# A change to a kernel

A Trainium2 kernel in Tile for eight cores. Each change is traced through the code before it is run; then its result is given, and at the end why.

## The inputs

From the reference program:

~~~python
kernel_name = 'mk_xattn_ffn_d1_seqx_r8_bc0f2d'
~~~

The reference program's inputs, by name, type and shape, before any split over the cores:

~~~text
x: bfloat16 [16, 128, 256]
ctx_2048: bfloat16 [16, 128, 256]
L0_xattn_time_decay: bfloat16 [256]
L0_xattn_time_first: bfloat16 [256]
L0_ffn_gate_w: bfloat16 [704, 256]
L0_ffn_up_w: bfloat16 [704, 256]
L0_ffn_down_w: bfloat16 [256, 704]
L0_ffn_gate_s: bfloat16 [704]
L0_ffn_up_s: bfloat16 [704]
L0_ffn_down_s: bfloat16 [256]
~~~

## The kernel

This version passes the check below.

~~~python
import concourse.bass as bass
import concourse.tile as tile
from concourse import mybir
from concourse.libnrt import (
    PhysicalAddress,
    get_dma_mask_from_physical,
    logical_to_physical_core_id,
)
BF = mybir.dt.bfloat16
F32 = mybir.dt.float32
ACTF = mybir.ActivationFunctionType
ALU = mybir.AluOpType
ET = mybir.EngineType
EPS = 1e-5
NS = 88
CN = [120, 120, 116, 116, 116, 116]
CO = [0, 120, 240, 356, 472, 588]
GROUPS = [[1, 2, 3], [4, 5, 6, 7]]
def input_shard_spec():
    s = ("core_a", "core_b", "hbm")
    return {
        "x": (s, None, None),
        "ctx_2048": (s, None, None),
        "L0_ffn_gate_w": (s, None),
        "L0_ffn_up_w": (s, None),
        "L0_ffn_down_w": (s, None),
        "L0_ffn_gate_s": (s,),
        "L0_ffn_up_s": (s,),
        "L0_ffn_down_s": (s,),
    }
def kernel(tc, ins, outs):
    nc = tc.nc
    x, ctx = ins["x"], ins["ctx_2048"]
    td, tf = ins["L0_xattn_time_decay"], ins["L0_xattn_time_first"]
    gw, uw, dw = ins["L0_ffn_gate_w"], ins["L0_ffn_up_w"], ins["L0_ffn_down_w"]
    gs, us, ds = ins["L0_ffn_gate_s"], ins["L0_ffn_up_s"], ins["L0_ffn_down_s"]
    out = outs[0]
    ve, sc, gp, pe, sy = nc.vector, nc.scalar, nc.gpsimd, nc.tensor, nc.sync
    B2 = range(2)
    with (
        tc.sbuf_pool(name="sb", bufs=1) as sb,
        tc.psum_pool(name="ps", bufs=1) as ps,
        tc.manual_schedule(engines={ET.PE, ET.DVE, ET.Activation, ET.SP, ET.Pool}),
    ):
        def T(shape, dt, name):
            return sb.tile(shape, dt, name=name)
        xt = [T([128, 256], BF, f"xt{b}") for b in B2]
        ct = T([128, 2, 256], BF, "ct")
        gun = T([NS, 2, 256], BF, "gun")
        dn = T([32, 708], BF, "dn")
        tdc, tdr, tfr = T([128, 2], BF, "tdc"), T([1, 256], BF, "tdr"), T([1, 256], BF, "tfr")
        gst, ust, dst_ = T([NS, 1], BF, "gst"), T([NS, 1], BF, "ust"), T([32, 1], BF, "dst")
        mineG, mineD = T([128, 4, NS], BF, "mineG"), T([120, 6 * 32], BF, "mineD")
        allG, allD = T([128, 4, 8, NS], BF, "allG"), T([120, 8, 6 * 32], BF, "allD")
        every = [T([128, 7, 256], BF, f"every{b}") for b in B2]
        mine = [T([128, 256], BF, f"mine{b}") for b in B2]
        I2, negI = T([128, 2, 128], BF, "I2"), T([128, 128], BF, "negI")
        I = I2[:, 0, :]
        I1 = I2[:, 1, :]
        sc.preload_act_table_set("natural_log_exp_and_others")
        sy.dma_start(out=xt[0][:], in_=x[0])
        sc.dma_start(out=tdr[:], in_=td[:].rearrange("(a c) -> a c", a=1))
        sy.dma_start(out=xt[1][:], in_=x[1])
        sc.dma_start(out=tdc[:], in_=td[:].rearrange("(a p) -> p a", p=128))
        sy.dma_start(out=ct[:], in_=ctx[:, :, :].rearrange("b p c -> p b c"))
        sy.dma_start(out=tfr[:], in_=tf[:].rearrange("(a c) -> a c", a=1))
        sy.dma_start(out=gun[:, 0, :], in_=gw[:, :])
        sy.dma_start(out=gun[:, 1, :], in_=uw[:, :])
        sy.dma_start(out=dn[:, 0:704], in_=dw[:, :])
        Z = T([128, 512], BF, "Z")
        ve.memset(Z[:], 0.0)
        ve.memset(I2[:], 0.0)
        ve.memset(negI[:], 0.0)
        gp.affine_select(out=I2[:], in_=I2[:], compare_op=ALU.not_equal, fill=1.0, base=0,
                         pattern=[[0, 2], [-1, 128]], channel_multiplier=1)
        gp.affine_select(out=negI[:], in_=negI[:], compare_op=ALU.not_equal, fill=-1.0, base=0,
                         pattern=[[-1, 128]], channel_multiplier=1)
        gp.dma_start(out=gst[:], in_=gs[:].rearrange("(p a) -> p a", a=1))
        gp.dma_start(out=ust[:], in_=us[:].rearrange("(p a) -> p a", a=1))
        gp.dma_start(out=dst_[:], in_=ds[:].rearrange("(p a) -> p a", a=1))
        epst = T([128, 1], F32, "epst")
        nhalf = T([128, 1], F32, "nhalf")
        ve.memset(epst[:], EPS)
        ve.memset(nhalf[:], -0.5)
        one, none = T([1, 128], BF, "one"), T([1, 128], BF, "none")
        ve.memset(one[:], 1.0)
        ve.memset(none[:], -1.0)
        At = [T([128, 2, 129], BF, f"At{b}") for b in B2]
        Bt = [T([128, 2, 129], BF, f"Bt{b}") for b in B2]
        Gv = [T([128, 2, 129], BF, f"Gv{b}") for b in B2]
        FG = [T([128, 2, 2, 129], F32, f"FG{b}") for b in B2]
        Pt = [T([128, 2, 129], BF, f"Pt{b}") for b in B2]
        Et = [T([128, 2, 128], BF, f"Et{b}") for b in B2]
        for b in B2:
            ve.memset(FG[b][:, :, :, 0:1], 0.0)
            ve.memset(Gv[b][:, :, 0:1], 0.0)
            ve.memset(Pt[b][:, :, 0:1], 0.0)
            ve.memset(Et[b][:, :, 0:1], 1.0)
        ve.memset(dn[:, 704:708], 0.0)
        wdec = T([128, 2], F32, "wdec")
        er, eh, el = T([1, 256], F32, "er"), T([1, 256], BF, "eh"), T([1, 256], BF, "el")
        with tc.collective(replica_groups=[list(range(8))],
                           shared_outs=[allG[:], allD[:], every[0][:], every[1][:]],
                           sems=3 + len(GROUPS)) as cc:
            stt = {}
            def stats(src, nm):
                st, mv = T([128, 6], F32, f"st{nm}"), T([128, 2], F32, f"mv{nm}")
                ve.bn_stats(out=st[:], in_=src)
                ve.bn_aggr(out=mv[:], in_=st[:])
                stt[nm] = mv
            def rstd_act(nm):
                rs, mv = T([128, 1], F32, f"rs{nm}"), stt[nm]
                sc.activation(rs[:], mv[:, 1:2], ACTF.Ln, bias=epst[:, 0:1])
                sc.activation(rs[:], rs[:], ACTF.Exp, scale=-0.5)
                stt[nm + "r"] = rs
            def rstd_pool(nm):
                rs, mv = T([128, 1], F32, f"rs{nm}"), stt[nm]
                ve.tensor_scalar(out=rs[:], in0=mv[:, 1:2], scalar1=EPS, scalar2=None, op0=ALU.add)
                gp.tensor_tensor(out=rs[:], in0=rs[:], in1=nhalf[:], op=ALU.pow)
                stt[nm + "r"] = rs
            def norm(src, dst, nm):
                ve.tensor_scalar(out=dst, in0=src, scalar1=stt[nm][:, 0:1], scalar2=stt[nm + "r"][:, 0:1],
                                 op0=ALU.subtract, op1=ALU.mult)
            def mm(o, l, r, start=False):
                pe.matmul(o, lhsT=l, rhs=r, start=start, stop=True, skip_group_check=True)
            kt = [T([128, 256], BF, f"kt{b}") for b in B2]
            vT = T([128, 2, 2, 128], BF, "vT")
            def bank(name, tag, shape=(128, 2, 2, 128), dt=F32):
                return ps.tile(list(shape), dt, name=name, tag=tag, bufs=1)
            names = []
            def busy(n, name="p5", w=256):
                t = bank(f"busy{len(names)}", name, (128, 512))
                names.append(t)
                for _ in range(n):
                    mm(t[:, 0:w], Z[:, 0:128], Z[:, 0:w], start=True)
            busy(7, "p3", 512)
            X0 = [bank("X00", "p0", (128, 2, 128)), bank("X01", "p1", (128, 2, 128))]
            X1 = bank("X1", "p3")
            XF = [X0, [X1[:, 0], X1[:, 1]]]
            XE = [bank("XE0", "p2"), bank("XE1", "p4")]
            def kT(b):
                for c in B2:
                    mm(XF[b][c][:, 1, :], kt[b][:, c * 128:(c + 1) * 128], I, start=(b == 0 or c == 0))
                for c in B2:
                    mm(XE[b][:, 0, c, :], kt[b][:, c * 128:(c + 1) * 128], I, start=(c == 0))
            def wF(b, c):
                s = slice(c * 128, (c + 1) * 128)
                mm(XF[b][c][:, 0, :], eh[:, s], none[:])
                mm(XF[b][c][:, 0, :], el[:, s], none[:])
            def uE(b):
                for c in B2:
                    mm(XE[b][:, 0, c, :], tfr[:, c * 128:(c + 1) * 128], one[:])
            def vTr():
                vps = bank("vps", "p5", (128, 2, 2, 128), BF)
                for b in B2:
                    for c in B2:
                        pe.transpose(vps[:, b, c, :], ct[:, b, c * 128:(c + 1) * 128], I)
                return vps
            def scanP(b, c):
                ve.tensor_tensor_scan(Pt[b][:, c, 1:129], wdec[:, c:c + 1].to_broadcast([128, 128]),
                                      XF[b][c][:, 1, :], -1e38, ALU.add, ALU.max)
            def diffs(b, c):
                mm(XF[b][c][:, 0, :], I, Pt[b][:, c, 0:128])
                mm(XF[b][c][:, :, :], negI[:], Pt[b][:, c:c + 1, 1:129].to_broadcast([128, 2, 128]))
            def diffE(b):
                mm(XE[b][:, 0], negI[:], Pt[b][:, :, 0:128])
            Ev = [T([128, 2, 128], BF, f"Ev{b}") for b in B2]
            N = [T([128, 2, 128], BF, f"N{b}") for b in B2]
            LD = [T([128, 2, 128], F32, f"LD{b}") for b in B2]
            R = [T([128, 2, 128], BF, f"R{b}") for b in B2]
            yT = [T([128, 2, 128], BF, f"yT{b}") for b in B2]
            def expFG(b, c):
                sc.activation(FG[b][:, :, c, 1:129], XF[b][c][:, :, :], ACTF.Exp)
            def expE(b):
                sc.activation(Et[b][:, :, 1:128], XE[b][:, 0, :, 1:128], ACTF.Exp)
            def gv(b, c):
                gp.tensor_mul(out=Gv[b][:, c, 1:129], in0=FG[b][:, 1, c, 1:129], in1=vT[:, b, c, :])
            def ev(b):
                gp.tensor_mul(out=Ev[b][:], in0=Et[b][:], in1=vT[:, b])
            def flat(ap):
                return ap.rearrange("p c t -> p (c t)")
            def scan(dst, d1, b):
                ve.tensor_tensor_scan(flat(dst[b][:]), flat(FG[b][:, 0]), flat(d1), 0.0, ALU.mult, ALU.add)
            def scanc(dst, d1, b, c):
                ve.tensor_tensor_scan(dst[b][:, c], FG[b][:, 0, c], d1[:, c], 0.0, ALU.mult, ALU.add)
            def emin(b):
                ve.tensor_scalar(out=Et[b][:], in0=Et[b][:], scalar1=float(2.0 ** 60), scalar2=None, op0=ALU.min)
            def den(b):
                mm(XE[b][:, 1], I, Et[b][:])
                mm(XE[b][:, 1], I, Bt[b][:, :, 0:128])
            def recip(b):
                sc.activation(LD[b][:], XE[b][:, 1], ACTF.Ln)
                sc.activation(R[b][:], LD[b][:], ACTF.Exp, scale=-1.0)
            def num(b):
                ve.tensor_tensor(out=N[b][:], in0=At[b][:, :, 0:128], in1=Ev[b][:], op=ALU.add)
            def yy(b):
                ve.tensor_tensor(out=yT[b][:], in0=N[b][:], in1=R[b][:], op=ALU.mult)
            gps, dps = bank("gps", "p6", (128, 4, NS)), bank("dps", "p7", (128, 6, 32))
            ht = [T([128, 256], BF, f"ht{b}") for b in B2]
            hT = T([128, 2, 2, 128], BF, "hT")
            hd = T([128, 6, 2, 128], BF, "hd")
            acc = []
            def resid(b):
                acc.append(bank(f"acc{b}", f"p{6 + b}", (128, 256)))
                mm(acc[b][:], I, xt[b][:], start=True)
            def addy(b):
                for c in B2:
                    mm(acc[b][:, c * 128:(c + 1) * 128], yT[b][:, c, :], I)
            def hTr(b):
                hp = bank(f"hp{b}", "p5", (128, 2, 128), BF)
                for c in B2:
                    pe.transpose(hp[:, c, :], ht[b][:, c * 128:(c + 1) * 128], I)
                return hp
            gflat = allG[:].rearrange("p g r k -> p g (r k)")
            gut = {}
            def gate_up(b, p):
                n = CN[2 * p]
                gu = bank(f"gu{b}{p}", f"p{(3 * b + p) % 5}")
                gut[b, p] = gu
                first = True
                for q in B2:
                    for jj in B2:
                        o = CO[2 * p + jj]
                        for c in B2:
                            mm(gu[0:n, q, jj, :], gflat[:, 2 * q + c, o:o + n], hT[:, b, c, :], start=first)
                            first = False
            def silu(b, p):
                n = CN[2 * p]
                sg = sb.tile([128, 2, 128], BF, name="sg", bufs=3)
                sc.activation(sg[0:n], gut[b, p][0:n, 0], ACTF.Silu)
                ve.tensor_tensor(out=hd[0:n, 2 * p:2 * p + 2, b, :], in0=gut[b, p][0:n, 1], in1=sg[0:n], op=ALU.mult)
            def down(b, p):
                for jj in B2:
                    j = 2 * p + jj
                    n = CN[j]
                    mm(acc[b][:], hd[0:n, j, b, :], allD[0:n, :, j * 32:j * 32 + 32])
            stats(xt[0][:], "a0")
            sc.activation(er[:], tdr[:], ACTF.Exp)
            rstd_act("a0")
            sc.activation(eh[:], tdr[:], ACTF.Exp)
            sc.activation(wdec[:], tdc[:], ACTF.Exp)
            gp.tensor_scalar(out=wdec[:], in0=wdec[:], scalar1=-1.0, scalar2=None, op0=ALU.mult)
            gp.tensor_sub(out=el[:], in0=er[:], in1=eh[:])
            norm(xt[0][:], kt[0][:], "a0")
            stats(xt[1][:], "a1")
            rstd_act("a1")
            kT(0)
            uE(0)
            vps = vTr()
            sc.copy(out=vT[:, 0], in_=vps[:, 0])
            sc.copy(out=vT[:, 1], in_=vps[:, 1])
            scanP(0, 0)
            scanP(0, 1)
            norm(xt[1][:], kt[1][:], "a1")
            for c in B2:
                wF(0, c)
                diffs(0, c)
            diffE(0)
            dg = T([NS, 2, NS], BF, "dg")
            dd = T([32, 32], BF, "dd")
            for q, s in enumerate((gst, ust)):
                gp.tensor_mul(out=dg[:, q, :], in0=I[0:NS, 0:NS], in1=s[:].to_broadcast([NS, NS]))
            gp.tensor_mul(out=dd[:], in0=I[0:32, 0:32], in1=dst_[:].to_broadcast([32, 32]))
            kT(1)
            uE(1)
            expFG(0, 0)
            expFG(0, 1)
            expE(0)
            gv(0, 0)
            gv(0, 1)
            for q in B2:
                for c in B2:
                    mm(gps[:, 2 * q + c, :], gun[:, q, c * 128:(c + 1) * 128], dg[:, q, :], start=(q + c == 0))
            for j in range(6):
                mm(dps[0:120, j, :], dn[:, CO[j]:CO[j] + 120], dd[:], start=(j == 0))
            sc.copy(out=mineG[:], in_=gps[:])
            gi = cc.remote_dma_broadcast_einops(allG[:], mineG[:], remote_sem=cc.sems[0], repeat="R p g k -> S p g R k")
            scanc(Bt, FG[0][:, 1], 0, 0)
            scanP(1, 0)
            scanc(Bt, FG[0][:, 1], 0, 1)
            scanP(1, 1)
            emin(0)
            ev(0)
            busy(4)
            for c in B2:
                wF(1, c)
            for c in B2:
                diffs(1, c)
            diffE(1)
            den(0)
            sc.copy(out=mineD[:], in_=dps[0:120].rearrange("p j d -> p (j d)"))
            expFG(1, 0)
            expFG(1, 1)
            expE(1)
            recip(0)
            gv(1, 0)
            gv(1, 1)
            di = cc.remote_dma_broadcast_einops(allD[:], mineD[:], remote_sem=cc.sems[1], repeat="R p f -> S p R f")
            resid(0)
            resid(1)
            busy(4)
            scan(At, Gv[0][:], 0)
            num(0)
            emin(1)
            ev(1)
            scan(Bt, FG[1][:, 1], 1)
            den(1)
            busy(2)
            yy(0)
            addy(0)
            busy(8)
            recip(1)
            scan(At, Gv[1][:], 1)
            stats(acc[0][:], "b0")
            rstd_act("b0")
            sc.preload_act_table_set("silu_and_others")
            num(1)
            yy(1)
            addy(1)
            busy(3)
            norm(acc[0][:], ht[0][:], "b0")
            hp = hTr(0)
            stats(acc[1][:], "b1")
            rstd_pool("b1")
            ve.tensor_copy(out=hT[:, 0], in_=hp[:])
            busy(5, "p4")
            cc.wait_inc(cc.sems[0], gi, acquire=[allG[:]])
            cc.wait_inc(cc.sems[1], di, acquire=[allD[:]])
            gate_up(0, 0)
            norm(acc[1][:], ht[1][:], "b1")
            silu(0, 0)
            gate_up(0, 1)
            hp = hTr(1)
            ve.tensor_copy(out=hT[:, 1], in_=hp[:])
            gate_up(0, 2)
            silu(0, 1)
            gate_up(1, 0)
            silu(0, 2)
            down(0, 0)
            down(0, 1)
            gate_up(1, 1)
            silu(1, 0)
            down(0, 2)
            gate_up(1, 2)
            silu(1, 1)
            sc.copy(out=mine[0][:], in_=acc[0][:])
            down(1, 0)
            silu(1, 2)
            down(1, 1)
            down(1, 2)
            ve.tensor_copy(out=mine[1][:], in_=acc[1][:])
            ov = out[:, :, :].rearrange("(r b) p c -> b p r c", b=2)
            for arm in tc.SwitchCoreId([ET.Pool, ET.SP], n=256):
                r = arm.logical % 8
                tgt = logical_to_physical_core_id(arm.logical - r, arm.node_id_4, trn_type="TRN2")
                pa = PhysicalAddress.from_phys(tgt, node_id=arm.node_id_4)
                if r == 0:
                    sy.dma_start(out=ov[0][:, 0:1, :], in_=mine[0][:].rearrange("p (a c) -> p a c", a=1))
                    cc.wait_inc(cc.sems[2], 8 * 7, acquire=[every[0][:]])
                    sy.dma_start(out=ov[0][:, 1:8, :], in_=every[0][:])
                    sy.dma_start(out=ov[1][:, 0:1, :], in_=mine[1][:].rearrange("p (a c) -> p a c", a=1))
                    for i, g in enumerate(GROUPS):
                        s, e = g[0] - 1, g[-1]
                        cc.wait_inc(cc.sems[3 + i], 8 * len(g), acquire=[every[1][:, s:e]])
                        sy.dma_start(out=ov[1][:, s + 1:e + 1, :], in_=every[1][:, s:e, :])
                    continue
                avail = get_dma_mask_from_physical(arm.pa.phys, tgt)
                engs = [e for e in range(16) if avail >> e & 1]
                mask = sum(1 << e for e in engs[:8])
                for b in B2:
                    sem = cc.sems[2] if b == 0 else cc.sems[3 + [r in g for g in GROUPS].index(True)]
                    cc.remote_dma(every[b][:, r - 1, :], mine[b][:], remote_sem=sem,
                                  pid=pa.pnc, routing_id=pa.rid, dma_engine_mask=mask)
~~~

## The check

Each version is built for the chip and then run in the instruction-level simulator with its race detector on. The run must end, and the outputs must be finite and agree with the reference within bounds. A version can fail by a data race, a semaphore race, a deadlock, NaN or inf, wrong values, a read of memory that it has not written, or a refusal by the build. The simulator fills memory that was never written with NaN and refuses most reads of bytes that still belong to an earlier tile. Tile gives a tile its slot at its first write; tiles of one tag take their slots in the order in which the code first writes them, while other ready work may be reordered; a deadlock over slots is found when the kernel is built.

## Change 1, to the kernel above

~~~diff
--- before.py
+++ after.py
@@ -15,7 +15,6 @@
 NS = 88
 CN = [120, 120, 116, 116, 116, 116]
 CO = [0, 120, 240, 356, 472, 588]
-GROUPS = [[1, 2, 3], [4, 5, 6, 7]]
 def input_shard_spec():
     s = ("core_a", "core_b", "hbm")
     return {
@@ -52,28 +51,26 @@
         gst, ust, dst_ = T([NS, 1], BF, "gst"), T([NS, 1], BF, "ust"), T([32, 1], BF, "dst")
         mineG, mineD = T([128, 4, NS], BF, "mineG"), T([120, 6 * 32], BF, "mineD")
         allG, allD = T([128, 4, 8, NS], BF, "allG"), T([120, 8, 6 * 32], BF, "allD")
-        every = [T([128, 7, 256], BF, f"every{b}") for b in B2]
+        every = [T([128, 8, 256], BF, f"every{b}") for b in B2]
         mine = [T([128, 256], BF, f"mine{b}") for b in B2]
-        I2, negI = T([128, 2, 128], BF, "I2"), T([128, 128], BF, "negI")
-        I = I2[:, 0, :]
-        I1 = I2[:, 1, :]
+        I, negI = T([128, 128], BF, "I")[:], T([128, 128], BF, "negI")[:]
         sc.preload_act_table_set("natural_log_exp_and_others")
         sy.dma_start(out=xt[0][:], in_=x[0])
         sc.dma_start(out=tdr[:], in_=td[:].rearrange("(a c) -> a c", a=1))
         sy.dma_start(out=xt[1][:], in_=x[1])
         sc.dma_start(out=tdc[:], in_=td[:].rearrange("(a p) -> p a", p=128))
+        sy.dma_start(out=tfr[:], in_=tf[:].rearrange("(a c) -> a c", a=1))
         sy.dma_start(out=ct[:], in_=ctx[:, :, :].rearrange("b p c -> p b c"))
-        sy.dma_start(out=tfr[:], in_=tf[:].rearrange("(a c) -> a c", a=1))
         sy.dma_start(out=gun[:, 0, :], in_=gw[:, :])
         sy.dma_start(out=gun[:, 1, :], in_=uw[:, :])
         sy.dma_start(out=dn[:, 0:704], in_=dw[:, :])
         Z = T([128, 512], BF, "Z")
         ve.memset(Z[:], 0.0)
-        ve.memset(I2[:], 0.0)
-        ve.memset(negI[:], 0.0)
-        gp.affine_select(out=I2[:], in_=I2[:], compare_op=ALU.not_equal, fill=1.0, base=0,
-                         pattern=[[0, 2], [-1, 128]], channel_multiplier=1)
-        gp.affine_select(out=negI[:], in_=negI[:], compare_op=ALU.not_equal, fill=-1.0, base=0,
+        ve.memset(I, 0.0)
+        ve.memset(negI, 0.0)
+        gp.affine_select(out=I, in_=I, compare_op=ALU.not_equal, fill=1.0, base=0,
+                         pattern=[[-1, 128]], channel_multiplier=1)
+        gp.affine_select(out=negI, in_=negI, compare_op=ALU.not_equal, fill=-1.0, base=0,
                          pattern=[[-1, 128]], channel_multiplier=1)
         gp.dma_start(out=gst[:], in_=gs[:].rearrange("(p a) -> p a", a=1))
         gp.dma_start(out=ust[:], in_=us[:].rearrange("(p a) -> p a", a=1))
@@ -101,7 +98,7 @@
         er, eh, el = T([1, 256], F32, "er"), T([1, 256], BF, "eh"), T([1, 256], BF, "el")
         with tc.collective(replica_groups=[list(range(8))],
                            shared_outs=[allG[:], allD[:], every[0][:], every[1][:]],
-                           sems=3 + len(GROUPS)) as cc:
+                           sems=5) as cc:
             stt = {}
             def stats(src, nm):
                 st, mv = T([128, 6], F32, f"st{nm}"), T([128, 2], F32, f"mv{nm}")
@@ -134,45 +131,43 @@
                 for _ in range(n):
                     mm(t[:, 0:w], Z[:, 0:128], Z[:, 0:w], start=True)
             busy(7, "p3", 512)
-            X0 = [bank("X00", "p0", (128, 2, 128)), bank("X01", "p1", (128, 2, 128))]
-            X1 = bank("X1", "p3")
-            XF = [X0, [X1[:, 0], X1[:, 1]]]
+            XF = [[bank(f"X{b}{c}", t, (128, 2, 128)) for c, t in enumerate(ts)]
+                  for b, ts in enumerate((("p0", "p1"), ("p3", "p6")))]
             XE = [bank("XE0", "p2"), bank("XE1", "p4")]
-            def kT(b):
-                for c in B2:
-                    mm(XF[b][c][:, 1, :], kt[b][:, c * 128:(c + 1) * 128], I, start=(b == 0 or c == 0))
-                for c in B2:
-                    mm(XE[b][:, 0, c, :], kt[b][:, c * 128:(c + 1) * 128], I, start=(c == 0))
-            def wF(b, c):
-                s = slice(c * 128, (c + 1) * 128)
-                mm(XF[b][c][:, 0, :], eh[:, s], none[:])
-                mm(XF[b][c][:, 0, :], el[:, s], none[:])
-            def uE(b):
-                for c in B2:
-                    mm(XE[b][:, 0, c, :], tfr[:, c * 128:(c + 1) * 128], one[:])
-            def vTr():
-                vps = bank("vps", "p5", (128, 2, 2, 128), BF)
-                for b in B2:
-                    for c in B2:
-                        pe.transpose(vps[:, b, c, :], ct[:, b, c * 128:(c + 1) * 128], I)
+            gps, dps = bank("gps", "p0", (128, 4, NS)), bank("dps", "p1", (128, 6, 32))
+            def kTw(b):
+                for c in B2:
+                    s = slice(c * 128, (c + 1) * 128)
+                    mm(XF[b][c][:, 1, :], kt[b][:, s], negI, start=True)
+                    mm(XF[b][c][:, 0, :], eh[:, s], one[:])
+                    mm(XF[b][c][:, 0, :], el[:, s], one[:])
+            def kTu(b):
+                for c in B2:
+                    s = slice(c * 128, (c + 1) * 128)
+                    mm(XE[b][:, 0, c, :], kt[b][:, s], negI, start=(c == 0))
+                    mm(XE[b][:, 0, c, :], tfr[:, s], none[:])
+            def vTr(b):
+                vps = bank(f"vps{b}", "p5", (128, 2, 128), BF)
+                for c in B2:
+                    pe.transpose(vps[:, c, :], ct[:, b, c * 128:(c + 1) * 128], I)
                 return vps
             def scanP(b, c):
                 ve.tensor_tensor_scan(Pt[b][:, c, 1:129], wdec[:, c:c + 1].to_broadcast([128, 128]),
-                                      XF[b][c][:, 1, :], -1e38, ALU.add, ALU.max)
+                                      XF[b][c][:, 1, :], 1e38, ALU.add, ALU.min)
             def diffs(b, c):
                 mm(XF[b][c][:, 0, :], I, Pt[b][:, c, 0:128])
-                mm(XF[b][c][:, :, :], negI[:], Pt[b][:, c:c + 1, 1:129].to_broadcast([128, 2, 128]))
+                mm(XF[b][c][:, :, :], negI, Pt[b][:, c:c + 1, 1:129].to_broadcast([128, 2, 128]))
             def diffE(b):
-                mm(XE[b][:, 0], negI[:], Pt[b][:, :, 0:128])
+                mm(XE[b][:, 0], negI, Pt[b][:, :, 0:128])
             Ev = [T([128, 2, 128], BF, f"Ev{b}") for b in B2]
             N = [T([128, 2, 128], BF, f"N{b}") for b in B2]
             LD = [T([128, 2, 128], F32, f"LD{b}") for b in B2]
             R = [T([128, 2, 128], BF, f"R{b}") for b in B2]
             yT = [T([128, 2, 128], BF, f"yT{b}") for b in B2]
             def expFG(b, c):
-                sc.activation(FG[b][:, :, c, 1:129], XF[b][c][:, :, :], ACTF.Exp)
+                sc.activation(FG[b][:, :, c, 1:129], XF[b][c][:, :, :], ACTF.Exp, scale=-1.0)
             def expE(b):
-                sc.activation(Et[b][:, :, 1:128], XE[b][:, 0, :, 1:128], ACTF.Exp)
+                sc.activation(Et[b][:, :, 1:128], XE[b][:, 0, :, 1:128], ACTF.Exp, scale=-1.0)
             def gv(b, c):
                 gp.tensor_mul(out=Gv[b][:, c, 1:129], in0=FG[b][:, 1, c, 1:129], in1=vT[:, b, c, :])
             def ev(b):
@@ -195,7 +190,6 @@
                 ve.tensor_tensor(out=N[b][:], in0=At[b][:, :, 0:128], in1=Ev[b][:], op=ALU.add)
             def yy(b):
                 ve.tensor_tensor(out=yT[b][:], in0=N[b][:], in1=R[b][:], op=ALU.mult)
-            gps, dps = bank("gps", "p6", (128, 4, NS)), bank("dps", "p7", (128, 6, 32))
             ht = [T([128, 256], BF, f"ht{b}") for b in B2]
             hT = T([128, 2, 2, 128], BF, "hT")
             hd = T([128, 6, 2, 128], BF, "hd")
@@ -207,7 +201,7 @@
                 for c in B2:
                     mm(acc[b][:, c * 128:(c + 1) * 128], yT[b][:, c, :], I)
             def hTr(b):
-                hp = bank(f"hp{b}", "p5", (128, 2, 128), BF)
+                hp = bank(f"hp{b}", "p5" if b else "p3", (128, 2, 128), BF)
                 for c in B2:
                     pe.transpose(hp[:, c, :], ht[b][:, c * 128:(c + 1) * 128], I)
                 return hp
@@ -215,7 +209,7 @@
             gut = {}
             def gate_up(b, p):
                 n = CN[2 * p]
-                gu = bank(f"gu{b}{p}", f"p{(3 * b + p) % 5}")
+                gu = bank(f"gu{b}{p}", f"p{(0, 1, 2, 4, 3, 0)[3 * b + p]}")
                 gut[b, p] = gu
                 first = True
                 for q in B2:
@@ -234,40 +228,38 @@
                     j = 2 * p + jj
                     n = CN[j]
                     mm(acc[b][:], hd[0:n, j, b, :], allD[0:n, :, j * 32:j * 32 + 32])
+            dg = T([NS, 2, NS], BF, "dg")
+            dd = T([32, 32], BF, "dd")
             stats(xt[0][:], "a0")
             sc.activation(er[:], tdr[:], ACTF.Exp)
             rstd_act("a0")
-            sc.activation(eh[:], tdr[:], ACTF.Exp)
+            ve.tensor_copy(out=eh[:], in_=er[:])
+            gp.tensor_sub(out=el[:], in0=er[:], in1=eh[:])
+            stats(xt[1][:], "a1")
             sc.activation(wdec[:], tdc[:], ACTF.Exp)
-            gp.tensor_scalar(out=wdec[:], in0=wdec[:], scalar1=-1.0, scalar2=None, op0=ALU.mult)
-            gp.tensor_sub(out=el[:], in0=er[:], in1=eh[:])
+            rstd_act("a1")
             norm(xt[0][:], kt[0][:], "a0")
-            stats(xt[1][:], "a1")
-            rstd_act("a1")
-            kT(0)
-            uE(0)
-            vps = vTr()
-            sc.copy(out=vT[:, 0], in_=vps[:, 0])
-            sc.copy(out=vT[:, 1], in_=vps[:, 1])
-            scanP(0, 0)
-            scanP(0, 1)
-            norm(xt[1][:], kt[1][:], "a1")
-            for c in B2:
-                wF(0, c)
-                diffs(0, c)
-            diffE(0)
-            dg = T([NS, 2, NS], BF, "dg")
-            dd = T([32, 32], BF, "dd")
             for q, s in enumerate((gst, ust)):
                 gp.tensor_mul(out=dg[:, q, :], in0=I[0:NS, 0:NS], in1=s[:].to_broadcast([NS, NS]))
             gp.tensor_mul(out=dd[:], in0=I[0:32, 0:32], in1=dst_[:].to_broadcast([32, 32]))
-            kT(1)
-            uE(1)
+            kTw(0)
+            scanP(0, 0)
+            scanP(0, 1)
+            kTu(0)
+            vps = vTr(0)
+            sc.copy(out=vT[:, 0], in_=vps[:])
+            norm(xt[1][:], kt[1][:], "a1")
+            diffs(0, 0)
             expFG(0, 0)
+            gv(0, 0)
+            diffs(0, 1)
             expFG(0, 1)
+            gv(0, 1)
+            diffE(0)
             expE(0)
-            gv(0, 0)
-            gv(0, 1)
+            kTw(1)
+            vps = vTr(1)
+            kTu(1)
             for q in B2:
                 for c in B2:
                     mm(gps[:, 2 * q + c, :], gun[:, q, c * 128:(c + 1) * 128], dg[:, q, :], start=(q + c == 0))
@@ -275,40 +267,38 @@
                 mm(dps[0:120, j, :], dn[:, CO[j]:CO[j] + 120], dd[:], start=(j == 0))
             sc.copy(out=mineG[:], in_=gps[:])
             gi = cc.remote_dma_broadcast_einops(allG[:], mineG[:], remote_sem=cc.sems[0], repeat="R p g k -> S p g R k")
+            sc.copy(out=vT[:, 1], in_=vps[:])
+            busy(2)
             scanc(Bt, FG[0][:, 1], 0, 0)
             scanP(1, 0)
+            diffs(1, 0)
+            expFG(1, 0)
             scanc(Bt, FG[0][:, 1], 0, 1)
             scanP(1, 1)
             emin(0)
             ev(0)
-            busy(4)
-            for c in B2:
-                wF(1, c)
-            for c in B2:
-                diffs(1, c)
+            diffs(1, 1)
+            expFG(1, 1)
+            gv(1, 0)
+            gv(1, 1)
             diffE(1)
             den(0)
+            busy(4)
+            recip(0)
+            expE(1)
             sc.copy(out=mineD[:], in_=dps[0:120].rearrange("p j d -> p (j d)"))
-            expFG(1, 0)
-            expFG(1, 1)
-            expE(1)
-            recip(0)
-            gv(1, 0)
-            gv(1, 1)
             di = cc.remote_dma_broadcast_einops(allD[:], mineD[:], remote_sem=cc.sems[1], repeat="R p f -> S p R f")
+            scan(At, Gv[0][:], 0)
+            num(0)
+            scan(Bt, FG[1][:, 1], 1)
+            yy(0)
             resid(0)
             resid(1)
-            busy(4)
-            scan(At, Gv[0][:], 0)
-            num(0)
+            addy(0)
             emin(1)
             ev(1)
-            scan(Bt, FG[1][:, 1], 1)
             den(1)
-            busy(2)
-            yy(0)
-            addy(0)
-            busy(8)
+            busy(6)
             recip(1)
             scan(At, Gv[1][:], 1)
             stats(acc[0][:], "b0")
@@ -323,13 +313,13 @@
             stats(acc[1][:], "b1")
             rstd_pool("b1")
             ve.tensor_copy(out=hT[:, 0], in_=hp[:])
-            busy(5, "p4")
+            busy(5)
             cc.wait_inc(cc.sems[0], gi, acquire=[allG[:]])
             cc.wait_inc(cc.sems[1], di, acquire=[allD[:]])
             gate_up(0, 0)
+            gate_up(0, 1)
             norm(acc[1][:], ht[1][:], "b1")
             silu(0, 0)
-            gate_up(0, 1)
             hp = hTr(1)
             ve.tensor_copy(out=hT[:, 1], in_=hp[:])
             gate_up(0, 2)
@@ -348,26 +338,32 @@
             silu(1, 2)
             down(1, 1)
             down(1, 2)
-            ve.tensor_copy(out=mine[1][:], in_=acc[1][:])
-            ov = out[:, :, :].rearrange("(r b) p c -> b p r c", b=2)
-            for arm in tc.SwitchCoreId([ET.Pool, ET.SP], n=256):
+            sc.copy(out=mine[1][:, 0:128], in_=acc[1][:, 0:128])
+            ve.tensor_copy(out=mine[1][:, 128:256], in_=acc[1][:, 128:256])
+            H = 64
+            for arm in tc.SwitchCoreId([ET.Pool], n=256):
                 r = arm.logical % 8
+                if r == 0:
+                    continue
                 tgt = logical_to_physical_core_id(arm.logical - r, arm.node_id_4, trn_type="TRN2")
                 pa = PhysicalAddress.from_phys(tgt, node_id=arm.node_id_4)
-                if r == 0:
-                    sy.dma_start(out=ov[0][:, 0:1, :], in_=mine[0][:].rearrange("p (a c) -> p a c", a=1))
-                    cc.wait_inc(cc.sems[2], 8 * 7, acquire=[every[0][:]])
-                    sy.dma_start(out=ov[0][:, 1:8, :], in_=every[0][:])
-                    sy.dma_start(out=ov[1][:, 0:1, :], in_=mine[1][:].rearrange("p (a c) -> p a c", a=1))
-                    for i, g in enumerate(GROUPS):
-                        s, e = g[0] - 1, g[-1]
-                        cc.wait_inc(cc.sems[3 + i], 8 * len(g), acquire=[every[1][:, s:e]])
-                        sy.dma_start(out=ov[1][:, s + 1:e + 1, :], in_=every[1][:, s:e, :])
-                    continue
                 avail = get_dma_mask_from_physical(arm.pa.phys, tgt)
                 engs = [e for e in range(16) if avail >> e & 1]
                 mask = sum(1 << e for e in engs[:8])
-                for b in B2:
-                    sem = cc.sems[2] if b == 0 else cc.sems[3 + [r in g for g in GROUPS].index(True)]
-                    cc.remote_dma(every[b][:, r - 1, :], mine[b][:], remote_sem=sem,
-                                  pid=pa.pnc, routing_id=pa.rid, dma_engine_mask=mask)
+                to = dict(pid=pa.pnc, routing_id=pa.rid, dma_engine_mask=mask)
+                cc.remote_dma(every[0][:, r, :], mine[0][:], remote_sem=cc.sems[2], **to)
+                cc.remote_dma(every[1][0:H, r, :], mine[1][0:H, :], remote_sem=cc.sems[3], **to)
+            bi = cc.remote_dma_broadcast_einops(every[1][H:128], mine[1][H:128, :], remote_sem=cc.sems[4],
+                                                repeat="R p f -> S p R f")
+            ov = out[:, :, :].rearrange("(r b) p c -> b p r c", b=2)
+            for arm in tc.SwitchCoreId([ET.Pool, ET.SP], n=256):
+                if arm.logical % 8:
+                    continue
+                sy.dma_start(out=ov[0][:, 0:1, :], in_=mine[0][:].rearrange("p (a c) -> p a c", a=1))
+                cc.wait_inc(cc.sems[2], 8 * 7, acquire=[every[0][:]])
+                sy.dma_start(out=ov[0][:, 1:8, :], in_=every[0][:, 1:8, :])
+                sy.dma_start(out=ov[1][0:H, 0:1, :], in_=mine[1][0:H, :].rearrange("p (a c) -> p a c", a=1))
+                cc.wait_inc(cc.sems[3], 8 * 7, acquire=[every[1][0:H]])
+                sy.dma_start(out=ov[1][0:H, 1:8, :], in_=every[1][0:H, 1:8, :])
+                cc.wait_inc(cc.sems[4], bi, acquire=[every[1][H:128]])
+                sy.dma_start(out=ov[1][H:128], in_=every[1][H:128])
~~~

### Trace

1. The diff in order, without judgement.
- `GROUPS` goes. `every` grows from 7 to 8 slots. `I2` and the tile `negI` become APs `I` and `negI`. The `tfr` load moves ahead of `ct`. `sems=5`.
- `XF[1]` is split into X10 (p3) and X11 (p6). `gps` and `dps` move from p6/p7 to p0/p1.
- `kT/wF/uE` become `kTw/kTu` with signs flipped. `scanP` uses min, and the exps take `scale=-1.0`. `vps` is made once per batch.
- `hp0` moves to p3, and the `gu` tags become (0,1,2,4,3,0). `eh` is a DVE copy, and the negation of `wdec` goes.
- The main sequence is reordered and the `busy` counts change.
- The tail splits `mine[1]` over ACT and DVE. It sends batch 1 as a 64-partition direct DMA plus a broadcast of the upper half, with two core switches.

2. Names. `I` is already an AP, so `I[0:NS, 0:NS]` and the transposes slice or pass it directly. `I1` has no remaining user. `none[:]` and `one[:]` are still tile accesses. Both identities are zeroed by DVE and filled by `affine_select` on Pool before use. No name is left undefined.

3. Do the signs agree? `kTw` gives slot 1 = -k, and `wdec` is now +w. The scan computes P' = min(P'+w, -k) from 1e38, which is the negative of the old max scan. The zero in column 0 is its own negative. Slot 0 holds w + P'[t-1] - P'[t]; scaled by -1 this is -w + P[t-1] - P[t]. Slot 1 becomes k - P. XE holds -k - u - P'; negated, k + u - P. All three equal the old exponents.

4. Written bits. In `kTw`, the `start=True` matmul on slot 1 clears the whole bank's bits, as the Trainium skill's PSUM page describes. `eh` then overwrites slot 0 and `el` adds. X10 and X11 are separate banks, so each start clears only its own group. In `kTu`, start is set at c=0 only: -k at c0, -u adds, c1 finds clear bits and overwrites, -u adds. `den` finds slot 1 of XE clear, overwrites with Et and adds Bt. No partial sum is lost.

5. First values. `er` is written by ACT, `eh` by `ve.tensor_copy`, and `el` by Pool afterwards; `kTw(0)` follows. `vT[:, 0]` is copied before `gv(0,0)`, and `vT[:, 1]` before `gv(1,0)`. `vps` is rebound by `vTr(1)` only after the first copy, and the second copy takes the new tile. No NaN source appears.

6. Slots, bank by bank.
- p0: X00, last read by `expFG(0,0)`; gps, read by the `mineG` copy; gu00, read by `silu(0,0)`; gu12 after that.
- p1: X01, then dps, read by the `mineD` copy, then gu01.
- p2: XE0 ends at `recip(0)`, then gu02.
- p3: the first busy tile, X10, hp0, gu11. hp0 is read by the hT copy before `gate_up(1,1)`.
- p4: XE1 ends at `recip(1)`, then gu10.
- p5: vps0, vps1, busy tiles, hp1.
- p6: X11 ends at `expFG(1,1)`, then acc0. p7: acc1 only.

Each last reader precedes the next first write in the code.

7. Does engine order make a cycle? PE runs `diffs(0,*)`, `diffE(0)`, `kTw(1)`, `vTr(1)`, `kTu(1)`, gps, dps, busy(2), `diffs(1,0)`. `kTw(1)` needs `norm` a1, which DVE runs right after the two scanP calls. gps needs `dg` from Pool, issued before any `gv`. busy(2) needs the second vT copy, which ACT runs after `mineG`, which needs only the earlier gps. DVE then runs scanc, `scanP(1,0)`, scanc, `scanP(1,1)`, `emin(0)`; none waits on a later PE item.

In the middle, `den(0)` needs `emin(0)`, `recip(0)` needs `den(0)`, `yy(0)` needs `recip(0)` and `num(0)`, and `addy(0)` needs `yy(0)`. `emin(1)` follows `yy(0)` on DVE and needs `expE(1)`, which ACT runs after `recip(0)`. `den(1)` follows `addy(0)`. The chain runs forward only.

8. The split copy: `sc.copy(out=mine[1][:, 0:128], in_=acc[1][:, 0:128])` and the DVE copy of the other half read one bank. The Trainium skill's PSUM page counts ACT-read against DVE-read as a collision, even at disjoint columns. Both accesses are on the one tile `acc[1]`, and Tile serializes same-bank accesses of two engines within a tensor. The pair is ordered.

9. Counts at core 0. Arms r=1..7 each send `every[0][:, r, :]` with 8 engines on sems[2]: 7 x 8 = 56, equal to `8 * 7`. The same holds on sems[3] for partitions 0:64 of batch 1. Each wait asks for the full total, so partial completions from different senders cannot satisfy it early. Slot 0 of `every[0]` and of the lower half of `every[1]` is never written, but the reads take `1:8`, and slot 0 of the output comes from `mine`.

10. The broadcast: the source [64, 256] goes to [64, 8, 256] with `R p f -> S p R f`, the same form as `allD`. The read `every[1][H:128]` takes all eight slots, core 0's own included, after `cc.wait_inc(cc.sems[4], bi, ...)`. The direct DMAs touch partitions 0:64 and the broadcast 64:128, so destinations are disjoint. `mine[1]` is written by both engines before the Pool sends.

11. Do cores 1 to 7 suffer from never waiting on sems[4]? They receive broadcast rows and increments and never read them. No line clears or reuses sems[4], and nothing else touches those bytes. What the collective's exit does with an unawaited increment is not printed, so it stays a risk and no finding.

12. The first switch lists Pool only, and its body has only remote DMAs; the SP stores and waits sit in the second with both engines. `every` grows by 512 bytes per partition each, a small growth.

13. No step found a fault. The riskiest new access is the read of `every[1][H:128]` fed by the broadcast, closed at core 0 by the sems[4] wait. The doubt that remains is the unawaited arrivals on the other cores. The forecast is a pass.

Verdict before the run: it passes the check (chance of passing: 70 in 100).

### Result

The version failed with a semaphore race.

~~~text
concourse.bass_interp.WorkerRaceCondition: Worker process crashed during simulation: 2 (exit code 1), 3 (exit code 1), 4 (exit code 1), 5 (exit code 1), 6 (exit code 1), 7 (exit code 1), 8 (exit code 1)
Worker 2 raised bass_rust.SemaphoreRace: SP (I-5278) waits for semaphore $105 collective_4_88 >= 16, which counts Pool (I-1537) (incremented it to 22), but core 0 (I-923), which incremented it to 2, is not ordered after it: on hardware it may land before the wait and be what the wait sees instead.
(The other workers' errors are in this exception's `raised`, and on stderr.)
~~~

## Trying a fix

The message names worker 2: its SP waits for `collective_4_88`, likely `cc.sems[4]`, at 16; Pool raised it to 22, core 0 to 2. The broadcast pushes 2 from each of eight senders into every core, 16 in all. Yet the change announces `bi` only past `if arm.logical % 8: continue`. Elsewhere the join pads the missing 16. Three arrivals make 6, and 6 + 16 = 22, so Pool's increment is likely that pad. It satisfies the wait while real arrivals, core 0's included, remain unordered. Worker 1 is absent from the crashes, which fits core 0 alone needing no pad. Every receiver must announce its own 16, so the declaration belongs before the switch. `cc.sems[2]` and `cc.sems[3]` stay: only core 0 receives on them.

~~~diff
--- before.py
+++ after.py
@@ -356,4 +356,5 @@
             bi = cc.remote_dma_broadcast_einops(every[1][H:128], mine[1][H:128, :], remote_sem=cc.sems[4],
                                                 repeat="R p f -> S p R f")
+            cc.wait_inc(cc.sems[4], bi, acquire=[every[1][H:128]])
             ov = out[:, :, :].rearrange("(r b) p c -> b p r c", b=2)
             for arm in tc.SwitchCoreId([ET.Pool, ET.SP], n=256):
@@ -366,4 +367,3 @@
                 cc.wait_inc(cc.sems[3], 8 * 7, acquire=[every[1][0:H]])
                 sy.dma_start(out=ov[1][0:H, 1:8, :], in_=every[1][0:H, 1:8, :])
-                cc.wait_inc(cc.sems[4], bi, acquire=[every[1][H:128]])
                 sy.dma_start(out=ov[1][H:128], in_=every[1][H:128])
~~~

All eight cores now announce the 16 that they receive, so no pad is needed on `cc.sems[4]` and the final waits count only broadcast arrivals. Core 0's last store still reads after the acquire. If the wait is placed ahead of the switch, it holds no cycle, since every Pool sends before that switch. The main risk is a second fault in the reordered body or in the new tail that the first one hid. Chance of passing: 85 in 100.

The patched version passed the check.

The run confirms that announcing the broadcast count on every core ends the race and that no second fault stops the check; the patched version was not run on a chip. The patch cures the mismatch: all eight cores now wait for their 16 real arrivals. It keeps the whole change, with the store still in core 0's arm. Cores 1 to 7 give up only a final wait that padding could satisfy. Of the three senders that made the 6, the message names only core 0, which raised the slot to 2.

## Why change 1 failed

The rule that decides the case is that of the join: arms may announce different totals on one slot, and the join pads the others up to the largest. Every announced count is also waited for at the end of the kernel, so a core that reads nothing still waits on the slot. Padding is sound where each core announces all the real increments that it receives there, or none if it receives none. A real increment beyond the announced count is safe only when it is ordered after the wait or after the increments that the wait counted.

Before the change that held. The counts inside core 0's arm stood for `cc.remote_dma` sends that reach core 0 alone, and the two broadcasts, `gi` and `di`, were announced outside any arm, on every core.

The cores that pad take nothing from `every[1][H:128]`, and core 0 waits for the real 16.

The trace in hindsight. Step 11 reached the place and closed it wrongly. It asked whether cores 1 to 7 suffer from never waiting on `cc.sems[4]`, and left an unawaited increment as a risk and no finding. It treated `cc.wait_inc` inside the arm as concerning core 0 alone, without asking what the join does for arms that announce no count. Its premise is false as well: the padded count is waited for on those cores by the end of the kernel.

Comparing the two kinds of send would have shown the difference. `cc.sems[2]` and `cc.sems[3]` are raised by `cc.remote_dma` with the `pid=pa.pnc` that `to` holds, while `bi` is a broadcast that raises its slot on all eight cores, yet stands announced under `if arm.logical % 8: continue`. Step 10 relied on core 0's wait and did not compare the announced count with the pushes that the other cores receive.

The patched version passed with only that announcement moved, so the check finds no second fault.

To carry over. When a broadcast that raises a semaphore on every core is announced by a `wait_inc` inside a core-dependent arm, check the cores whose arm skips it: the join pads their count while the real increments still arrive.
